# A change to a kernel

A Trainium2 kernel in raw Bass. Each change is traced through the code before it is run; then its result is given, and at the end why.

## The inputs

From the reference program:

~~~python
kernel_name = 'mk_rec_standalone_d1_rec_r8_857b22'
~~~

The reference program's inputs, by name, type and shape:

~~~text
r_x: int32 [1024, 100]
L0_rec_W1: float32 [256, 5000]
L0_rec_b1: float32 [256]
L0_rec_W2: float32 [625, 256]
L0_rec_b2: float32 [625]
~~~

## The kernel

This version passes the check below.

~~~python
import concourse.bass as bass
import concourse.mybir as mybir
from contextlib import ExitStack
BATCH, IDS, N_IDS, D, CLASSES = 1024, 100, 5000, 256, 625
P = 128
LO = 128
LO_BITS = 7
HI = -(-N_IDS // LO)
ROUND = 1.5 * 2 ** 23
TILE = 128
TILES = BATCH // TILE
BANK = 512
D_HALVES = D // P
CUT = min(CLASSES, BANK)
BANKS_OF_CLASSES = ((0, CUT), (CUT, CLASSES))
LAST_PIECES = ((CUT, CLASSES), (0, CUT // 2), (CUT // 2, CUT))
COUNT_SLOTS = 3
STEPS = [(burst + lo, burst + hi) for burst in range(0, TILE, 32) for lo, hi in ((0, 11), (11, 22), (22, 32))]
COUNT_STEPS = len(STEPS)
BURSTS = COUNT_STEPS // COUNT_SLOTS
FIRST_BLOCKS = [(0, 32), (32, 64), (64, 96), (96, 118), (118, 128)]
BLOCKS = [(0, 64), (64, 96), (96, 128)]
CHUNKS = 10
CHUNK_HI = HI // CHUNKS
WHOLE_CHUNKS = [9]
LEFT = N_IDS - (HI - 1) * LO
LEFT_TILES = range(1, TILES - 1)
HI_BEFORE = [19, 26, 30, 34]
WARM_UP = 14
KEEP_WARM = 8
assert len(HI_BEFORE) == BURSTS and TILES % 2 == 0
assert LEFT == 8 and CHUNK_HI * CHUNKS == HI and 11 * HI <= BANK
def blocks_of(t):
    return FIRST_BLOCKS if t == 0 else BLOCKS
def blocks_until(t, row):
    earlier = sum(len(blocks_of(u)) for u in range(t))
    return earlier + 1 + [lo <= row < hi for lo, hi in blocks_of(t)].index(True)
def recommender(nc, ids, w1, b1, w2, b2, out):
    f32, f32r, bf16, i32 = mybir.dt.float32, mybir.dt.float32r, mybir.dt.bfloat16, mybir.dt.int32
    ALU, ACT = mybir.AluOpType, mybir.ActivationFunctionType
    with ExitStack() as ctx:
        def sb(name, shape, dt):
            return ctx.enter_context(nc.sbuf_tensor(name, shape, dt))
        def sem(name):
            return ctx.enter_context(nc.semaphore(name))
        ids_i = sb("ids_i", [IDS, BATCH], i32)
        lows_i = sb("lows_i", [IDS, TILE], i32)
        lows = sb("lows", [IDS, BATCH, 2], bf16)
        highs = sb("highs", [IDS, BATCH, 2], bf16)
        digit = sb("digit", [P, LO], bf16)
        hot = sb("hot", [IDS, TILE, LO + HI], bf16)
        bits = sb("bits", [P, 2, HI, TILE], f32r)
        with nc.sbuf_tensor("w1_place", [P, HI, 2, D], f32) as w1_place:
            w1_s = w1_place[:, :, 1, :]
        w_parts = sb("w_parts", [P, HI, 2, D], f32r)
        w2_s = sb("w2_s", [P, D_HALVES, CLASSES], f32)
        b1_s = sb("b1_s", [P, D_HALVES], f32)
        b2_s = sb("b2_s", [P, CLASSES], f32)
        ident = sb("ident", [P, P], f32)
        h_high = sb("h_high", [TILE, D], f32)
        h = sb("h", [TILE, D], f32)
        hT = sb("hT", [P, 2, D_HALVES, TILE], f32)
        y = sb("y", [TILE, 2, CLASSES], f32)
        w_left = sb("w_left", [TILE, LEFT, D], f32)
        left_bits = sb("left_bits", [TILE, 2, LEFT], f32)
        left_terms = sb("left_terms", [TILE, LEFT, D], f32)
        g_x, g_shift, g_id, g_part, g_high, g_whole, g_low = [left_terms[0:IDS, n, 0:TILE] for n in range(7)]
        left_dram = nc.dram_tensor("left_dram", (LEFT, TILE), f32).ap()
        counts = ctx.enter_context(nc.psum_tensor("counts", [P, COUNT_SLOTS, BANK], f32))
        digit_bank = ctx.enter_context(nc.psum_tensor("digit_bank", [P, BANK], f32))
        digit_psum = digit_bank[:, 0:LO // 2].bitcast(bf16)
        wrap_psum = digit_bank[0:IDS, TILE:2 * TILE]
        id_psum = digit_bank[0:IDS, 2 * TILE:3 * TILE].bitcast(i32)
        acc = ctx.enter_context(nc.psum_tensor("acc", [TILE, 2 * BANK], f32))
        fin = ctx.enter_context(nc.psum_tensor("fin", [P, 2 * BANK], f32))
        hT_psum = [acc[:, half * BANK:half * BANK + D].rearrange("p (c b) -> p c b", c=D_HALVES)
                   for half in range(2)]
        ids_landed = [sem(f"ids_landed{n}") for n in range(2)]
        small_landed = sem("small_landed")
        w_landed = [sem(f"w_landed{c}") for c in range(CHUNKS)]
        const_made = sem("const_made")
        vec_chain = sem("vec_chain")
        digit_in_psum = sem("digit_in_psum")
        digits_int = sem("digits_int")
        g_widened = sem("g_widened")
        g_chain = sem("g_chain")
        g_digits = sem("g_digits")
        lows_first = sem("lows_first")
        highs_first = sem("highs_first")
        digits_ready = sem("digits_ready")
        w_high_ready = sem("w_high_ready")
        w_low_ready = sem("w_low_ready")
        w1_used = sem("w1_used")
        hot_ready = sem("hot_ready")
        counted = sem("counted")
        bits_ready = sem("bits_ready")
        acc_ready = sem("acc_ready")
        h_high_ready = sem("h_high_ready")
        h_ready = sem("h_ready")
        hT_in_psum = sem("hT_in_psum")
        hT_half_ready = sem("hT_half_ready")
        hT_ready = sem("hT_ready")
        fin_ready = sem("fin_ready")
        y_ready = sem("y_ready")
        w_left_landed = sem("w_left_landed")
        left_stored = sem("left_stored")
        left_landed = [sem(f"left_landed{half}") for half in range(2)]
        left_multiplied = sem("left_multiplied")
        left_chain = sem("left_chain")
        left_added = sem("left_added")
        y_stored = [sem(f"y_stored{half}") for half in range(2)]
        pieces = [(0, 2 * TILE), (2 * TILE, BATCH)]
        def rows_of(t):
            return slice(t * TILE, (t + 1) * TILE)
        def chunk(c):
            return slice(c * CHUNK_HI, (c + 1) * CHUNK_HI)
        def widen(copy, to, ints, t):
            return copy(to[:, rows_of(t), :], ints.unsqueeze(2).broadcast_to([IDS, TILE, 2]))
        block = ctx.enter_context(nc.Block())
        @block.sync
        def _(sp):
            for c in range(CHUNKS):
                if c in (0, 4):
                    lo, hi = pieces[c // 4]
                    sp.dma_start(ids_i[:, lo:hi], ids[:, lo:hi]).then_inc(ids_landed[c // 4], 16)
                sp.dma_start(w1_s[:, chunk(c), :], w1[:, chunk(c), :]).then_inc(w_landed[c], 16)
            sp.dma_start(w2_s[:, :, :], w2).then_inc(small_landed, 16)
            sp.dma_start(b1_s[:, :], b1).then_inc(small_landed, 16)
            sp.dma_start(b2_s[:, :], b2.broadcast_to([P, CLASSES])).then_inc(small_landed, 16)
            def store(t, lo=0, hi=CLASSES):
                sp.dma_start(out[rows_of(t), lo:hi], y[:, t % 2, lo:hi]).then_inc(y_stored[t % 2], 16)
            def turn_left_bits(t):
                sp.wait_ge(bits_ready, (t + 1) * COUNT_STEPS)
                sp.dma_start(left_dram[:, :], bits[0:LEFT, t % 2, HI - 1, :].bitcast(f32)).then_inc(left_stored, 16)
                n = LEFT_TILES.index(t)
                sp.wait_ge(left_stored, 16 * (n + 1))
                if t - 2 in LEFT_TILES:
                    sp.wait_ge(left_multiplied, n - 1)
                sp.dma_start(left_bits[:, t % 2, :], left_dram.rearrange("l b -> b l"), allow_slow_non_contiguous=True)                    .then_inc(left_landed[t % 2], 16)
                sp.wait_ge(left_landed[t % 2], 16 * (n // 2 + 1))
            turn_left_bits(1)
            for t in range(TILES - 1):
                sp.wait_ge(y_ready, t + 1)
                store(t)
                if t + 2 in LEFT_TILES:
                    turn_left_bits(t + 2)
            for n in (0, 2):
                sp.wait_ge(y_ready, TILES + n)
                store(TILES - 1, *LAST_PIECES[n])
            sp.wait_ge(y_stored[0], 16 * (TILES // 2))
            sp.wait_ge(y_stored[1], 16 * (TILES // 2 + 2))
        @block.gpsimd
        def _(pool):
            nc.gpsimd.iota(digit[:, :], pattern=[[1, LO]], base=0, channel_multiplier=0,
                           allow_small_or_imprecise_dtypes=True).then_inc(const_made, 1)
            nc.gpsimd.memset(ident[:, :], 0.0).then_inc(const_made, 1)
            pool.wait_ge(const_made, 2)
            nc.gpsimd.affine_select(out=ident[:, :], in_=ident[:, :], compare_op=ALU.not_equal, fill=1.0,
                                    base=0, pattern=[[-1, P]], channel_multiplier=1).then_inc(const_made, 1)
            def split_low(c):
                pool.wait_ge(w_high_ready, c + 1)
                if c in WHOLE_CHUNKS:
                    pool.wait_ge(w1_used, WHOLE_CHUNKS.index(c) + 1)
                nc.gpsimd.tensor_tensor(w_parts[:, chunk(c), 1, :], w1_s[:, chunk(c), :],
                                        w_parts[:, chunk(c), 0, :].bitcast(f32), ALU.subtract)\
                    .then_inc(w_low_ready, 1)
            pool.wait_ge(lows_first, 1)
            pool.wait_ge(g_widened, 1)
            nc.gpsimd.tensor_scalar(g_shift, g_x, 0.0, float(N_IDS + 1), ALU.is_lt, ALU.mult).then_inc(g_chain, 1)
            pool.wait_ge(g_chain, 1)
            nc.gpsimd.tensor_tensor(g_id, g_x, g_shift, ALU.add).then_inc(g_chain, 1)
            pool.wait_ge(g_chain, 2)
            nc.gpsimd.tensor_scalar(g_part, g_id, (LO - 1) / 2, 1 / LO, ALU.subtract, ALU.mult)\
                .then_inc(g_chain, 1)
            pool.wait_ge(g_chain, 3)
            nc.gpsimd.tensor_scalar(g_high, g_part, ROUND, ROUND, ALU.add, ALU.subtract).then_inc(g_chain, 1)
            pool.wait_ge(g_chain, 4)
            nc.gpsimd.tensor_scalar(g_whole, g_high, float(LO), None, ALU.mult).then_inc(g_chain, 1)
            pool.wait_ge(g_chain, 5)
            nc.gpsimd.tensor_tensor(g_low, g_id, g_whole, ALU.subtract).then_inc(g_digits, 1)
            for c in range(CHUNKS):
                split_low(c)
            def sum_left(t):
                n = LEFT_TILES.index(t)
                pool.wait_ge(left_landed[t % 2], 16 * (n // 2 + 1))
                if n > 0:
                    pool.wait_ge(left_added, n)
                nc.gpsimd.tensor_tensor(
                    left_terms[:, :, :], w_left[:, :, :],
                    left_bits[:, t % 2, :].unsqueeze(2).broadcast_to([TILE, LEFT, D]), ALU.mult)\
                    .then_inc(left_multiplied, 1)
                pool.wait_ge(left_multiplied, n + 1)
                for m, many in enumerate((4, 2, 1)):
                    nc.gpsimd.tensor_tensor(left_terms[:, 0:many, :], left_terms[:, 0:many, :],
                                            left_terms[:, many:2 * many, :], ALU.add).then_inc(left_chain, 1)
                    pool.wait_ge(left_chain, 3 * n + m + 1)
            def add_left(t):
                pool.wait_ge(h_high_ready, t + 1)
                nc.gpsimd.tensor_tensor(h_high[:, :], h_high[:, :], left_terms[:, 0, :], ALU.add).then_inc(left_added, 1)
            pool.wait_ge(w_left_landed, LEFT // 2 * 16)
            for t in LEFT_TILES:
                sum_left(t)
                add_left(t)
        @block.vector
        def _(dve):
            def cut(t, wrap, x_new, low, high):
                x = ids_i[:, rows_of(t)]
                cuts = t if t == 0 else t - 1
                if cuts > 0:
                    dve.wait_ge(digits_int, cuts)
                nc.vector.tensor_scalar(wrap, x, 0.0, float(N_IDS + 1), ALU.is_lt, ALU.mult).then_inc(vec_chain, 1)
                dve.wait_ge(vec_chain, 3 * cuts + 1)
                nc.vector.tensor_tensor(x_new, x, wrap, ALU.add).then_inc(vec_chain, 1)
                dve.wait_ge(vec_chain, 3 * cuts + 2)
                nc.vector.tensor_scalar(low, x_new, LO - 1, None, ALU.bitwise_and).then_inc(vec_chain, 1)
                nc.vector.tensor_scalar(high, x_new, LO_BITS, None, ALU.arith_shift_right).then_inc(digits_int, 1)
            def cut_past_gpsimd(t):
                cut(t, wrap_psum, id_psum, lows_i[:, :], ids_i[:, rows_of(t)])
            def one_hot(t, n):
                lo, hi = blocks_of(t)[n]
                if t > 0:
                    if n == 0:
                        dve.wait_ge(digits_ready, t)
                    dve.wait_ge(counted, (t - 1) * COUNT_STEPS + hi // 32 * COUNT_SLOTS)
                rows = slice(t * TILE + lo, t * TILE + hi)
                for digits, at, width in ((lows, 0, LO), (highs, LO, HI)):
                    if t == 0 and n == 0 and digits is highs:
                        dve.wait_ge(highs_first, 1)
                    last = nc.vector.tensor_tensor(
                        hot[:, lo:hi, at:at + width].rearrange("m b (v w) -> m b v w", w=2),
                        digits[:, rows, :].unsqueeze(2).broadcast_to([IDS, hi - lo, width // 2, 2]),
                        digit_psum[0:IDS, 0:width].rearrange("m (v w) -> m v w", w=2).unsqueeze(1)
                        .broadcast_to([IDS, hi - lo, width // 2, 2]), ALU.is_equal)
                last.then_inc(hot_ready, 1)
            def add_halves(t):
                half = t % 2
                if t in LEFT_TILES:
                    dve.wait_ge(left_added, LEFT_TILES.index(t) + 1)
                else:
                    dve.wait_ge(h_high_ready, t + 1)
                if t > 0:
                    dve.wait_ge(hT_in_psum, t)
                nc.vector.tensor_tensor(h[:, :], acc[:, half * BANK + D:half * BANK + 2 * D], h_high[:, :], ALU.add)\
                    .then_inc(h_ready, 1)
            def finish(t):
                dve.wait_ge(fin_ready, t + 1)
                if t >= 2:
                    dve.wait_ge(y_stored[t % 2], (t // 2) * 16)
                nc.vector.tensor_tensor(y[:, t % 2, :], fin[:, 0:CLASSES], b2_s[:, :], ALU.add)\
                    .then_inc(y_ready, 1)
            dve.wait_ge(const_made, 1)
            nc.vector.tensor_copy(digit_bank[:, 0:LO // 2].bitcast(i32), digit[:, :].bitcast(i32))\
                .then_inc(digit_in_psum, 1)
            dve.wait_ge(ids_landed[0], 16)
            first_low, first_high = lows_i[:, :], ids_i[:, rows_of(0)]
            cut(0, first_low.bitcast(f32), first_high, first_low, first_high)
            dve.wait_ge(digit_in_psum, 1)
            dve.wait_ge(vec_chain, 3)
            widen(nc.vector.tensor_copy, lows, first_low, 0).then_inc(lows_first, 1)
            dve.wait_ge(lows_first, 1)
            for n in range(len(FIRST_BLOCKS)):
                one_hot(0, n)
            one_hot(1, 0)
            one_hot(1, 1)
            dve.wait_ge(ids_landed[1], 16)
            cut_past_gpsimd(2)
            one_hot(1, 2)
            dve.wait_ge(small_landed, 3 * 16)
            for t in range(TILES - 1):
                if t + 2 < TILES:
                    one_hot(t + 2, 0)
                add_halves(t)
                if t + 3 < TILES:
                    cut_past_gpsimd(t + 3)
                if t + 2 < TILES:
                    one_hot(t + 2, 1)
                    one_hot(t + 2, 2)
                    finish(t)
            add_halves(TILES - 1)
            finish(TILES - 2)
            dve.wait_ge(y_stored[1], (TILES // 2 - 1) * 16)
            for n, (lo, hi) in enumerate(LAST_PIECES):
                dve.wait_ge(fin_ready, TILES + n)
                nc.vector.tensor_tensor(y[:, 1, lo:hi], counts[:, n, 0:hi - lo], b2_s[:, lo:hi], ALU.add)\
                    .then_inc(y_ready, 1)
        @block.scalar
        def _(act):
            def widen_tile(t):
                copy = lambda to, ints: nc.scalar.activation(to, ints, ACT.Copy)
                if t == 1:
                    act.wait_ge(g_digits, 1)
                    widen(copy, lows, g_low, t)
                    widen(copy, highs, g_high, t).then_inc(digits_ready, 1)
                    return
                act.wait_ge(digits_int, max(t, 1))
                if t > 0:
                    widen(copy, lows, lows_i[:, :], t)
                widen(copy, highs, ids_i[:, rows_of(t)], t).then_inc(highs_first if t == 0 else digits_ready, 1)
            def split_high(c):
                act.wait_ge(w_landed[c], 16)
                nc.scalar.activation(w_parts[:, chunk(c), 0, :], w1_s[:, chunk(c), :], ACT.Copy)\
                    .then_inc(w_high_ready, 1)
            def to_bits(t, step):
                lo, hi = STEPS[step]
                act.wait_ge(counted, t * COUNT_STEPS + step + 1)
                if step == 0 and t >= 2:
                    act.wait_ge(acc_ready, t - 1)
                    if t - 2 in LEFT_TILES:
                        act.wait_ge(left_landed[t % 2], 16 * (LEFT_TILES.index(t - 2) // 2 + 1))
                nc.scalar.activation(
                    bits[:, t % 2, :, lo:hi],
                    counts[:, step % COUNT_SLOTS, 0:(hi - lo) * HI].rearrange("p (b k) -> p k b", k=HI),
                    ACT.Sign).then_inc(bits_ready, 1)
            def take_high(t):
                act.wait_ge(acc_ready, t + 1)
                if t > 0:
                    act.wait_ge(h_ready, t)
                nc.scalar.activation(h_high[:, :], acc[:, t % 2 * BANK:t % 2 * BANK + D], ACT.Copy)\
                    .then_inc(h_high_ready, 1)
            def take_hT(t):
                act.wait_ge(hT_in_psum, t + 1)
                for c in range(D_HALVES):
                    last = nc.scalar.activation(hT[:, t % 2, c, :], hT_psum[t % 2][:, c, :], ACT.Identity,
                                                bias=b1_s[:, c:c + 1])
                    if t == TILES - 1 and c == 0:
                        last.then_inc(hT_half_ready, 1)
                last.then_inc(hT_ready, 1)
            def burst_to_bits(t, burst):
                for step in range(burst * COUNT_SLOTS, (burst + 1) * COUNT_SLOTS):
                    to_bits(t, step)
            def load_left(n):
                nc.scalar.dma_start(w_left[:, n:n + 2, :], w1[n:n + 2, HI - 1:HI, :].rearrange("l o d -> o l d")
                                    .broadcast_to([TILE, 2, D])).then_inc(w_left_landed, 16)
            act.wait_ge(ids_landed[0], 16)
            nc.scalar.activation(g_x, ids_i[:, rows_of(1)], ACT.Copy).then_inc(g_widened, 1)
            widen_tile(0)
            split_high(0)
            split_high(1)
            widen_tile(1)
            burst_to_bits(0, 0)
            split_high(2)
            burst_to_bits(0, 1)
            split_high(3)
            burst_to_bits(0, 2)
            burst_to_bits(0, 3)
            split_high(4)
            for c in range(5, CHUNKS - 1):
                split_high(c)
            burst_to_bits(1, 0)
            load_left(0)
            split_high(CHUNKS - 1)
            load_left(2)
            burst_to_bits(1, 1)
            load_left(4)
            widen_tile(2)
            burst_to_bits(1, 2)
            load_left(6)
            burst_to_bits(1, 3)
            act.wait_ge(small_landed, 3 * 16)
            for t in range(TILES):
                take_high(t)
                for burst in range(BURSTS):
                    if t + 2 < TILES:
                        burst_to_bits(t + 2, burst)
                    if burst == 0:
                        take_hT(t)
                    if burst == 1 and t + 3 < TILES:
                        widen_tile(t + 3)
            lo, hi = LAST_PIECES[1]
            act.wait_ge(y_ready, TILES + 1)
            nc.scalar.dma_start(out[rows_of(TILES - 1), lo:hi], y[:, 1, lo:hi]).then_inc(y_stored[1], 16)
        @block.tensor
        def _(pe):
            def count(t, burst):
                made = 0
                for step in range(burst * COUNT_SLOTS, (burst + 1) * COUNT_SLOTS):
                    if blocks_until(t, STEPS[step][1] - 1) > made:
                        made = blocks_until(t, STEPS[step][1] - 1)
                        pe.wait_ge(hot_ready, made)
                    if t * COUNT_STEPS + step >= COUNT_SLOTS:
                        pe.wait_ge(bits_ready, t * COUNT_STEPS + step - COUNT_SLOTS + 1)
                    lo, hi = STEPS[step]
                    for r in range(lo, hi):
                        last = nc.tensor.matmul(counts[:, step % COUNT_SLOTS, (r - lo) * HI:(r - lo + 1) * HI],
                                                hot[:, r, 0:LO], hot[:, r, LO:LO + HI], start=True, stop=True)
                    last.then_inc(counted, 1)
            def keep_warm(times):
                for _ in range(times):
                    nc.tensor.matmul(fin[:, 0:P], ident[:, :], ident[:, :], start=True, stop=True)
            def first_layer(t, lo, hi):
                half = t % 2
                if lo == 0:
                    pe.wait_ge(bits_ready, (t + 1) * COUNT_STEPS)
                    if t >= 2:
                        pe.wait_ge(h_ready, t - 1)
                end = HI - 1 if t in LEFT_TILES else HI
                for k in range(lo, min(hi, end)):
                    if t == 1 and k % CHUNK_HI == 0:
                        pe.wait_ge(w_low_ready, k // CHUNK_HI + 1)
                    last = nc.tensor.matmul(acc[:, half * BANK:(half + 1) * BANK], bits[:, half, k, :],
                                            w_parts[:, k].rearrange("p x d -> p (x d)"),
                                            start=(k == 0), stop=(k == end - 1))
                if hi == HI:
                    last.then_inc(acc_ready, 1)
            def first_tile(c, last_one=False):
                for k in range(c * CHUNK_HI, (c + 1) * CHUNK_HI):
                    if c in WHOLE_CHUNKS:
                        if k % CHUNK_HI == 0:
                            pe.wait_ge(w_landed[c], 16)
                        last = nc.tensor.matmul(acc[:, 0:D], bits[:, 0, k, :].bitcast(f32), w1_s[:, k, :],
                                                start=False, stop=False)
                    else:
                        if k % CHUNK_HI == 0:
                            pe.wait_ge(w_low_ready, c + 1)
                        last = nc.tensor.matmul(acc[:, 0:BANK], bits[:, 0, k, :],
                                                w_parts[:, k].rearrange("p x d -> p (x d)"), start=(k == 0),
                                                stop=(last_one and (k + 1) % CHUNK_HI == 0))
                if c in WHOLE_CHUNKS:
                    last.then_inc(w1_used, 1)
                elif last_one:
                    last.then_inc(acc_ready, 1)
            def transpose_h(t):
                pe.wait_ge(h_ready, t + 1)
                for c in range(D_HALVES):
                    last = nc.tensor.transpose(hT_psum[t % 2][:, c, :], h[:, c * P:(c + 1) * P], ident[:, :])
                last.then_inc(hT_in_psum, 1)
            def products(t, part, c):
                lo, hi = BANKS_OF_CLASSES[part]
                return nc.tensor.matmul(fin[:, lo:hi], hT[:, t % 2, c, :], w2_s[:, c, lo:hi],
                                        start=(c == 0), stop=(c == D_HALVES - 1))
            def last_products(n, c):
                lo, hi = LAST_PIECES[n]
                return nc.tensor.matmul(counts[:, n, 0:hi - lo], hT[:, 1, c, :], w2_s[:, c, lo:hi],
                                        start=(c == 0), stop=(c == D_HALVES - 1))
            def second_layer(t):
                pe.wait_ge(hT_ready, t + 1)
                if t > 0:
                    pe.wait_ge(y_ready, t)
                for part in range(2):
                    for c in range(D_HALVES):
                        last = products(t, part, c)
                last.then_inc(fin_ready, 1)
            pe.wait_ge(const_made, 3)
            keep_warm(WARM_UP)
            for burst in range(BURSTS):
                count(0, burst)
                if burst < BURSTS - 1:
                    keep_warm(KEEP_WARM)
            pe.wait_ge(bits_ready, COUNT_STEPS)
            for c in range(5):
                first_tile(c)
            count(1, 0)
            first_tile(9)
            count(1, 1)
            first_tile(5)
            count(1, 2)
            first_tile(6)
            first_tile(7)
            count(1, 3)
            first_tile(8, last_one=True)
            pe.wait_ge(small_landed, 3 * 16)
            for t in range(TILES - 2):
                done = 0
                for n, before in enumerate(HI_BEFORE):
                    first_layer(t + 1, done, before)
                    done = before
                    if n == 1:
                        second_layer(t)
                    count(t + 2, n)
                    if n == 0:
                        transpose_h(t)
                first_layer(t + 1, done, HI)
            t = TILES - 2
            first_layer(t + 1, 0, HI_BEFORE[1])
            transpose_h(t)
            first_layer(t + 1, HI_BEFORE[1], HI)
            pe.wait_ge(hT_ready, TILES - 1)
            pe.wait_ge(y_ready, TILES - 2)
            products(t, 1, 0)
            products(t, 1, 1)
            products(t, 0, 0)
            transpose_h(TILES - 1)
            products(t, 0, 1).then_inc(fin_ready, 1)
            pe.wait_ge(hT_half_ready, 1)
            for n in range(len(LAST_PIECES)):
                last_products(n, 0)
            pe.wait_ge(hT_ready, TILES)
            for n in range(len(LAST_PIECES)):
                last_products(n, 1).then_inc(fin_ready, 1)
def kernel(r_x, L0_rec_W1, L0_rec_b1, L0_rec_W2, L0_rec_b2):
    import numpy as np
    import concourse.bacc as bacc
    from concourse.bass_utils import run_bass_kernel_spmd
    w1 = np.zeros((HI * LO, D), np.float32)
    w1[:N_IDS] = np.asarray(L0_rec_W1).T
    arrays = {
        "ids": np.ascontiguousarray(np.asarray(r_x).T),
        "w1": np.ascontiguousarray(w1.reshape(HI, LO, D).transpose(1, 0, 2)),
        "b1": np.ascontiguousarray(np.asarray(L0_rec_b1).reshape(D_HALVES, P).T),
        "w2": np.ascontiguousarray(np.asarray(L0_rec_W2).T.reshape(D_HALVES, P, CLASSES).transpose(1, 0, 2)),
        "b2": np.ascontiguousarray(np.asarray(L0_rec_b2).reshape(1, CLASSES)),
    }
    nc = bacc.Bacc("TRN2", target_bir_lowering=False, num_devices=1)
    drams = [nc.dram_tensor(name, a.shape, mybir.dt.from_np(a.dtype), kind="ExternalInput").ap()
             for name, a in arrays.items()]
    out = nc.dram_tensor("out", (BATCH, CLASSES), mybir.dt.float32, kind="ExternalOutput").ap()
    recommender(nc, *drams, out)
    return run_bass_kernel_spmd(nc, [arrays], core_ids=[0]).results[0]["out"]
~~~

## The check

Each version is built for the chip and then run in the instruction-level simulator with its race detector on. The run must end, and the outputs must be finite and agree with the reference within bounds. A version can fail by a data race, a semaphore race, a deadlock, NaN or inf, wrong values, a read of memory that it has not written, or a refusal by the build. The simulator fills memory that was never written with NaN and refuses most reads of bytes that still belong to an earlier tile.

## Change 1, to the kernel above

~~~diff
--- before.py
+++ after.py
@@ -14,24 +14,35 @@
 CUT = min(CLASSES, BANK)
 BANKS_OF_CLASSES = ((0, CUT), (CUT, CLASSES))
 LAST_PIECES = ((CUT, CLASSES), (0, CUT // 2), (CUT // 2, CUT))
-COUNT_SLOTS = 3
-STEPS = [(burst + lo, burst + hi) for burst in range(0, TILE, 32) for lo, hi in ((0, 11), (11, 22), (22, 32))]
-COUNT_STEPS = len(STEPS)
-BURSTS = COUNT_STEPS // COUNT_SLOTS
+COUNT_SLOTS = 4
+SHORT_STEPS, LONG_STEPS = [0, 11, 22, 32], [0, 11, 22, 33, 44, 54, 64]
+def burst_from(row, ends):
+    return [(row + lo, row + hi) for lo, hi in zip(ends, ends[1:])]
+EARLY_BURSTS = [burst_from(row, SHORT_STEPS) for row in range(0, TILE, 32)]
+SECOND_BURSTS = [burst_from(0, LONG_STEPS), burst_from(64, SHORT_STEPS), burst_from(96, SHORT_STEPS)]
+BURSTS = [burst_from(row, LONG_STEPS) for row in (0, 64)]
 FIRST_BLOCKS = [(0, 32), (32, 64), (64, 96), (96, 118), (118, 128)]
-BLOCKS = [(0, 64), (64, 96), (96, 128)]
+SECOND_BLOCKS = [(0, 64), (64, 96), (96, 128)]
+BLOCKS = [(0, 64), (64, 128)]
 CHUNKS = 10
 CHUNK_HI = HI // CHUNKS
 WHOLE_CHUNKS = [9]
 LEFT = N_IDS - (HI - 1) * LO
-LEFT_TILES = range(1, TILES - 1)
-HI_BEFORE = [19, 26, 30, 34]
+LEFT_TILES = range(1, TILES)
+HI_BEFORE = [15, 31]
 WARM_UP = 14
-KEEP_WARM = 8
-assert len(HI_BEFORE) == BURSTS and TILES % 2 == 0
+KEEP_WARM = [8, 8, 5]
+assert len(HI_BEFORE) == len(BURSTS) and TILES % 2 == 0
 assert LEFT == 8 and CHUNK_HI * CHUNKS == HI and 11 * HI <= BANK
 def blocks_of(t):
-    return FIRST_BLOCKS if t == 0 else BLOCKS
+    return (FIRST_BLOCKS, SECOND_BLOCKS)[t] if t < 2 else BLOCKS
+def bursts_of(t):
+    return (EARLY_BURSTS, SECOND_BURSTS)[t] if t < 2 else BURSTS
+def steps_of(t):
+    return [step for burst in bursts_of(t) for step in burst]
+def steps_until(t, row=TILE - 1):
+    earlier = sum(len(steps_of(u)) for u in range(t))
+    return earlier + 1 + [lo <= row < hi for lo, hi in steps_of(t)].index(True)
 def blocks_until(t, row):
     earlier = sum(len(blocks_of(u)) for u in range(t))
     return earlier + 1 + [lo <= row < hi for lo, hi in blocks_of(t)].index(True)
@@ -72,7 +83,10 @@
         wrap_psum = digit_bank[0:IDS, TILE:2 * TILE]
         id_psum = digit_bank[0:IDS, 2 * TILE:3 * TILE].bitcast(i32)
         acc = ctx.enter_context(nc.psum_tensor("acc", [TILE, 2 * BANK], f32))
-        fin = ctx.enter_context(nc.psum_tensor("fin", [P, 2 * BANK], f32))
+        fin = ctx.enter_context(nc.psum_tensor("fin", [P, BANK], f32))
+        def products_psum(t, part):
+            lo, hi = BANKS_OF_CLASSES[part]
+            return fin[:, lo:hi] if part == 0 else acc[:, t % 2 * BANK + D:t % 2 * BANK + D + hi - lo]
         hT_psum = [acc[:, half * BANK:half * BANK + D].rearrange("p (c b) -> p c b", c=D_HALVES)
                    for half in range(2)]
         ids_landed = [sem(f"ids_landed{n}") for n in range(2)]
@@ -108,6 +122,7 @@
         left_multiplied = sem("left_multiplied")
         left_chain = sem("left_chain")
         left_added = sem("left_added")
+        last_left = sem("last_left")
         y_stored = [sem(f"y_stored{half}") for half in range(2)]
         pieces = [(0, 2 * TILE), (2 * TILE, BATCH)]
         def rows_of(t):
@@ -130,11 +145,11 @@
             def store(t, lo=0, hi=CLASSES):
                 sp.dma_start(out[rows_of(t), lo:hi], y[:, t % 2, lo:hi]).then_inc(y_stored[t % 2], 16)
             def turn_left_bits(t):
-                sp.wait_ge(bits_ready, (t + 1) * COUNT_STEPS)
+                sp.wait_ge(bits_ready, steps_until(t))
                 sp.dma_start(left_dram[:, :], bits[0:LEFT, t % 2, HI - 1, :].bitcast(f32)).then_inc(left_stored, 16)
                 n = LEFT_TILES.index(t)
                 sp.wait_ge(left_stored, 16 * (n + 1))
-                if t - 2 in LEFT_TILES:
+                if n >= 2:
                     sp.wait_ge(left_multiplied, n - 1)
                 sp.dma_start(left_bits[:, t % 2, :], left_dram.rearrange("l b -> b l"), allow_slow_non_contiguous=True)                    .then_inc(left_landed[t % 2], 16)
                 sp.wait_ge(left_landed[t % 2], 16 * (n // 2 + 1))
@@ -198,7 +213,7 @@
                 pool.wait_ge(h_high_ready, t + 1)
                 nc.gpsimd.tensor_tensor(h_high[:, :], h_high[:, :], left_terms[:, 0, :], ALU.add).then_inc(left_added, 1)
             pool.wait_ge(w_left_landed, LEFT // 2 * 16)
-            for t in LEFT_TILES:
+            for t in LEFT_TILES[:-1]:
                 sum_left(t)
                 add_left(t)
         @block.vector
@@ -221,7 +236,7 @@
                 if t > 0:
                     if n == 0:
                         dve.wait_ge(digits_ready, t)
-                    dve.wait_ge(counted, (t - 1) * COUNT_STEPS + hi // 32 * COUNT_SLOTS)
+                    dve.wait_ge(counted, steps_until(t - 1, hi - 1))
                 rows = slice(t * TILE + lo, t * TILE + hi)
                 for digits, at, width in ((lows, 0, LO), (highs, LO, HI)):
                     if t == 0 and n == 0 and digits is highs:
@@ -232,6 +247,25 @@
                         digit_psum[0:IDS, 0:width].rearrange("m (v w) -> m v w", w=2).unsqueeze(1)
                         .broadcast_to([IDS, hi - lo, width // 2, 2]), ALU.is_equal)
                 last.then_inc(hot_ready, 1)
+            def add_last_halves(t):
+                dve.wait_ge(left_added, len(LEFT_TILES) - 1)
+                dve.wait_ge(left_landed[t % 2], 16 * ((len(LEFT_TILES) + 1) // 2))
+                nc.vector.tensor_tensor(
+                    left_terms[:, :, :], w_left[:, :, :],
+                    left_bits[:, t % 2, :].unsqueeze(2).broadcast_to([TILE, LEFT, D]), ALU.mult).then_inc(last_left, 1)
+                for m, many in enumerate((4, 2, 1)):
+                    dve.wait_ge(last_left, m + 1)
+                    nc.vector.tensor_tensor(left_terms[:, 0:many, :], left_terms[:, 0:many, :],
+                                            left_terms[:, many:2 * many, :], ALU.add).then_inc(last_left, 1)
+                dve.wait_ge(last_left, 4)
+                dve.wait_ge(acc_ready, t + 1)
+                low = t % 2 * BANK + D
+                nc.vector.tensor_tensor(left_terms[:, 1, :], acc[:, low:low + D], left_terms[:, 0, :], ALU.add)\
+                    .then_inc(last_left, 1)
+                dve.wait_ge(last_left, 5)
+                dve.wait_ge(h_high_ready, t + 1)
+                dve.wait_ge(hT_in_psum, t)
+                nc.vector.tensor_tensor(h[:, :], left_terms[:, 1, :], h_high[:, :], ALU.add).then_inc(h_ready, 1)
             def add_halves(t):
                 half = t % 2
                 if t in LEFT_TILES:
@@ -246,8 +280,9 @@
                 dve.wait_ge(fin_ready, t + 1)
                 if t >= 2:
                     dve.wait_ge(y_stored[t % 2], (t // 2) * 16)
-                nc.vector.tensor_tensor(y[:, t % 2, :], fin[:, 0:CLASSES], b2_s[:, :], ALU.add)\
-                    .then_inc(y_ready, 1)
+                for part, (lo, hi) in enumerate(BANKS_OF_CLASSES):
+                    last = nc.vector.tensor_tensor(y[:, t % 2, lo:hi], products_psum(t, part), b2_s[:, lo:hi], ALU.add)
+                last.then_inc(y_ready, 1)
             dve.wait_ge(const_made, 1)
             nc.vector.tensor_copy(digit_bank[:, 0:LO // 2].bitcast(i32), digit[:, :].bitcast(i32))\
                 .then_inc(digit_in_psum, 1)
@@ -274,9 +309,8 @@
                     cut_past_gpsimd(t + 3)
                 if t + 2 < TILES:
                     one_hot(t + 2, 1)
-                    one_hot(t + 2, 2)
                     finish(t)
-            add_halves(TILES - 1)
+            add_last_halves(TILES - 1)
             finish(TILES - 2)
             dve.wait_ge(y_stored[1], (TILES // 2 - 1) * 16)
             for n, (lo, hi) in enumerate(LAST_PIECES):
@@ -300,16 +334,15 @@
                 act.wait_ge(w_landed[c], 16)
                 nc.scalar.activation(w_parts[:, chunk(c), 0, :], w1_s[:, chunk(c), :], ACT.Copy)\
                     .then_inc(w_high_ready, 1)
-            def to_bits(t, step):
-                lo, hi = STEPS[step]
-                act.wait_ge(counted, t * COUNT_STEPS + step + 1)
-                if step == 0 and t >= 2:
+            def to_bits(t, lo, hi):
+                act.wait_ge(counted, steps_until(t, lo))
+                if lo == 0 and t >= 2:
                     act.wait_ge(acc_ready, t - 1)
                     if t - 2 in LEFT_TILES:
                         act.wait_ge(left_landed[t % 2], 16 * (LEFT_TILES.index(t - 2) // 2 + 1))
                 nc.scalar.activation(
                     bits[:, t % 2, :, lo:hi],
-                    counts[:, step % COUNT_SLOTS, 0:(hi - lo) * HI].rearrange("p (b k) -> p k b", k=HI),
+                    counts[:, (steps_until(t, lo) - 1) % COUNT_SLOTS, 0:(hi - lo) * HI].rearrange("p (b k) -> p k b", k=HI),
                     ACT.Sign).then_inc(bits_ready, 1)
             def take_high(t):
                 act.wait_ge(acc_ready, t + 1)
@@ -326,8 +359,8 @@
                         last.then_inc(hT_half_ready, 1)
                 last.then_inc(hT_ready, 1)
             def burst_to_bits(t, burst):
-                for step in range(burst * COUNT_SLOTS, (burst + 1) * COUNT_SLOTS):
-                    to_bits(t, step)
+                for lo, hi in bursts_of(t)[burst]:
+                    to_bits(t, lo, hi)
             def load_left(n):
                 nc.scalar.dma_start(w_left[:, n:n + 2, :], w1[n:n + 2, HI - 1:HI, :].rearrange("l o d -> o l d")
                                     .broadcast_to([TILE, 2, D])).then_inc(w_left_landed, 16)
@@ -341,9 +374,9 @@
             split_high(2)
             burst_to_bits(0, 1)
             split_high(3)
+            split_high(4)
             burst_to_bits(0, 2)
             burst_to_bits(0, 3)
-            split_high(4)
             for c in range(5, CHUNKS - 1):
                 split_high(c)
             burst_to_bits(1, 0)
@@ -353,18 +386,17 @@
             burst_to_bits(1, 1)
             load_left(4)
             widen_tile(2)
+            load_left(6)
             burst_to_bits(1, 2)
-            load_left(6)
-            burst_to_bits(1, 3)
             act.wait_ge(small_landed, 3 * 16)
             for t in range(TILES):
                 take_high(t)
-                for burst in range(BURSTS):
+                for burst in range(len(BURSTS)):
                     if t + 2 < TILES:
                         burst_to_bits(t + 2, burst)
                     if burst == 0:
                         take_hT(t)
-                    if burst == 1 and t + 3 < TILES:
+                    if burst == 0 and t + 3 < TILES:
                         widen_tile(t + 3)
             lo, hi = LAST_PIECES[1]
             act.wait_ge(y_ready, TILES + 1)
@@ -373,13 +405,13 @@
         def _(pe):
             def count(t, burst):
                 made = 0
-                for step in range(burst * COUNT_SLOTS, (burst + 1) * COUNT_SLOTS):
-                    if blocks_until(t, STEPS[step][1] - 1) > made:
-                        made = blocks_until(t, STEPS[step][1] - 1)
+                for lo, hi in bursts_of(t)[burst]:
+                    if blocks_until(t, hi - 1) > made:
+                        made = blocks_until(t, hi - 1)
                         pe.wait_ge(hot_ready, made)
-                    if t * COUNT_STEPS + step >= COUNT_SLOTS:
-                        pe.wait_ge(bits_ready, t * COUNT_STEPS + step - COUNT_SLOTS + 1)
-                    lo, hi = STEPS[step]
+                    step = steps_until(t, lo) - 1
+                    if step >= COUNT_SLOTS:
+                        pe.wait_ge(bits_ready, step - COUNT_SLOTS + 1)
                     for r in range(lo, hi):
                         last = nc.tensor.matmul(counts[:, step % COUNT_SLOTS, (r - lo) * HI:(r - lo + 1) * HI],
                                                 hot[:, r, 0:LO], hot[:, r, LO:LO + HI], start=True, stop=True)
@@ -390,9 +422,10 @@
             def first_layer(t, lo, hi):
                 half = t % 2
                 if lo == 0:
-                    pe.wait_ge(bits_ready, (t + 1) * COUNT_STEPS)
+                    pe.wait_ge(bits_ready, steps_until(t))
                     if t >= 2:
                         pe.wait_ge(h_ready, t - 1)
+                        pe.wait_ge(y_ready, t - 1)
                 end = HI - 1 if t in LEFT_TILES else HI
                 for k in range(lo, min(hi, end)):
                     if t == 1 and k % CHUNK_HI == 0:
@@ -426,7 +459,7 @@
                 last.then_inc(hT_in_psum, 1)
             def products(t, part, c):
                 lo, hi = BANKS_OF_CLASSES[part]
-                return nc.tensor.matmul(fin[:, lo:hi], hT[:, t % 2, c, :], w2_s[:, c, lo:hi],
+                return nc.tensor.matmul(products_psum(t, part), hT[:, t % 2, c, :], w2_s[:, c, lo:hi],
                                         start=(c == 0), stop=(c == D_HALVES - 1))
             def last_products(n, c):
                 lo, hi = LAST_PIECES[n]
@@ -442,21 +475,20 @@
                 last.then_inc(fin_ready, 1)
             pe.wait_ge(const_made, 3)
             keep_warm(WARM_UP)
-            for burst in range(BURSTS):
+            for burst in range(len(EARLY_BURSTS)):
                 count(0, burst)
-                if burst < BURSTS - 1:
-                    keep_warm(KEEP_WARM)
-            pe.wait_ge(bits_ready, COUNT_STEPS)
+                if burst < len(EARLY_BURSTS) - 1:
+                    keep_warm(KEEP_WARM[burst])
+            pe.wait_ge(bits_ready, steps_until(0))
             for c in range(5):
                 first_tile(c)
             count(1, 0)
             first_tile(9)
+            first_tile(5)
             count(1, 1)
-            first_tile(5)
-            count(1, 2)
             first_tile(6)
             first_tile(7)
-            count(1, 3)
+            count(1, 2)
             first_tile(8, last_one=True)
             pe.wait_ge(small_landed, 3 * 16)
             for t in range(TILES - 2):
@@ -471,9 +503,9 @@
                         transpose_h(t)
                 first_layer(t + 1, done, HI)
             t = TILES - 2
-            first_layer(t + 1, 0, HI_BEFORE[1])
+            first_layer(t + 1, 0, HI // 2)
             transpose_h(t)
-            first_layer(t + 1, HI_BEFORE[1], HI)
+            first_layer(t + 1, HI // 2, HI)
             pe.wait_ge(hT_ready, TILES - 1)
             pe.wait_ge(y_ready, TILES - 2)
             products(t, 1, 0)
~~~

### Trace

1. The diff in order.
- Constants: `COUNT_SLOTS` 3 to 4. Bursts become per-tile lists, tiles from 2 on use two blocks and two bursts, `LEFT_TILES` becomes 1..7, and `steps_until` replaces step arithmetic.
- PSUM: `fin` shrinks to one bank; part 1 of the products moves to `acc[:, t%2*BANK+D : +113]`.
- Semaphore `last_left` is new. SP waits `steps_until(t)` and gains `turn_left_bits(7)`.
- Pool runs `LEFT_TILES[:-1]`.
- Vector: `one_hot` wait, new `add_last_halves`, `finish` in two parts.
- Scalar: `to_bits` indexing; `split_high(4)`, `load_left(6)` and `widen_tile` move.
- Tensor: `count` indexing, `y_ready` wait in `first_layer`, `keep_warm` counts, order in the prologue, and the last split at `HI // 2`.

2. PSUM space: counts 4 banks, `digit_bank` 1, `acc` 2, `fin` 1, in all 8. The Trainium skill's PSUM page gives 8 banks of 2 KiB, so it fits exactly. Part 1 ends at column 256+113=369 of its bank, so no matmul crosses a bank.

3. Step counts. Tile 0: 4×3=12. Tile 1: 6+3+3=12. Later tiles: 6+6=12. `steps_until(2, 0)` is 25, so step 24 uses slot 0 on both `count` and `to_bits`. Widest step: 11×40=440 columns. `count` waits `bits_ready >= step - 3`: step 4 waits 1, step 24 waits 21, step 95 waits 92. ScalarE makes bits in the same order, so each wait names the slot's previous reader.

4. Can a six-step burst starve on four slots? `count(1, 0)` covers steps 12..17; step 17 waits 14, which needs two conversions of that burst. ScalarE reaches `burst_to_bits(1, 0)` after `split_high(5..8)`, which wait only for `w_landed`. In the main loop `count(t+2, 0)` needs ScalarE past `take_high(t)`, which waits `acc_ready >= t+1` and `h_ready >= t`, both produced earlier. No cycle.

5. Prologue order. `first_tile(5)` now precedes `count(1, 1)` and waits `w_low_ready >= 6`. Pool's `split_low(5)` needs `w_high_ready >= 6`, which ScalarE supplies before `burst_to_bits(1, 0)`. `split_low(9)` waits `w1_used`, incremented by `first_tile(9)` with no pool dependence other than earlier pool work. `split_high(4)` still raises `w_high_ready` in chunk order. The four `load_left` calls still total 64.

6. One-hot blocks: totals 5, 8, 10 and on. `blocks_until(2, 10)` is 9, met by `one_hot(2, 0)`; rows 64..127 need 10. `one_hot(2, 0)` waits `counted >= steps_until(1, 63)` = 18, which is the end of `count(1, 0)`. `one_hot(3, 0)` waits 30, the end of `count(2, 0)`. `one_hot(3, 1)` waits 36. The old rows are consumed before overwriting.

7. Moving `widen_tile(t+3)`: it waits `digits_int >= t+3`. VectorE's `cut_past_gpsimd(t+3)` comes after `add_halves(t)`, and ScalarE has already done `take_hT(t)`, which itself needed `h_ready >= t+1`. So VectorE is past `add_halves(t)`, and the cut follows without a wait on ScalarE beyond `digits_ready` of tile t+2. Its `lows_i` overwrite follows `one_hot(t+2, 0)`, which waited for that widening.

8. Part 1 in `acc`. At tile t, its bank first held the accumulator, then `hT_psum`. `second_layer(t)` waits `hT_ready >= t+1`, so ScalarE has read the transpose, and VectorE read the low half before `h_ready >= t+1`, on which the transpose waited. The open group then is `first_layer(t+1)`, in the other bank. Thus the new `start=True` clears no live bits.

9. Is part 1 overwritten before `finish(t)` reads it? `first_layer(t+2)` waits `pe.wait_ge(y_ready, t - 1)` in its own index, that is t+1, after `finish(t)`. For first_layer(2) it is 1, for first_layer(7) it is 6. `y_ready` is raised by the second part, after the first on VectorE; the Trainium skill calls that queue strict FIFO, with a DRAIN after every op. `finish(0)` follows `one_hot(2, 1)`, whose `counted >= 24` is already met, and `fin_ready >= 1`, raised before `count(2, 1)`. No cycle.

10. Tile 7's left rows. SP at t=5 waits `y_ready >= 6`, stores, then runs `turn_left_bits(7)`: n=6, `left_stored >= 112`, `left_multiplied >= 5`. The latter means tile 5's multiply (n=4), the last reader of `left_bits` half 1, is done. `left_landed[1]` reaches 64 after tiles 1, 3, 5, 7. VectorE waits 16×((7+1)//2)=64. It agrees.

11. `add_last_halves(7)` buffers. `left_added >= 6` follows pool's `add_left(6)`, so pool is finished with `left_terms`, and `w_left` was waited for by pool before that. `last_left`: multiply 1, additions to 2, 3, 4, then the accumulator addition to 5; waits 1, 2, 3, 4, 5 match. Row 1 is rewritten only after the final tree addition read it. `h_high` holds tile 7's high half after `h_high_ready >= 8`; pool no longer writes it. Each `tensor_tensor` has at most one PSUM input. `h` waits `hT_in_psum >= 7`, from `transpose_h(6)`.

12. `first_layer(7)`: k 0..19, then 20..38 with `end` 39, `stop` at 38, and `acc_ready` becomes 8 since `hi == HI`. Row group 39 is supplied by the left sum, so the value is complete.

13. Tail cycle? `transpose_h(7)` waits `h_ready >= 8`; `add_last_halves` waits `acc_ready >= 8`, `h_high_ready >= 8`, both before it in PE and ScalarE order. Then `products(6, 0, 1)` raises `fin_ready` to 7 and `finish(6)` reads `fin` and `acc` bank 0. `transpose_h(7)` writes bank 1. Last pieces use counts banks 0..2, whose readers finished at `bits_ready >= 96`. `y_stored[1]` ends at 6×16. No cycle.

14. Does the new early read collide? After `acc_ready >= 8`, VectorE reads `acc[:, low:low + D]` while ScalarE's `take_high(7)` reads columns 512..767: both in `acc` bank 1, unordered, since the `h_high_ready` wait comes after the read. The Trainium skill's PSUM page says simultaneous reads by two engines raise `PSUM_COLLISION` on the chip. Both are reads, of disjoint columns, so no bytes race; whether the simulator's detector counts read against read in one bank is not settled by the printed lines. This is the one exposed place.

15. Weighing. Buffers, counts, slots and waits all close. The riskiest new access by reuse, part 1 in `acc`, is closed by `pe.wait_ge(y_ready, t - 1)`. The remaining risk is the paired bank 1 reads of step 14, a hazard on silicon that writes nothing. The forecast is a pass, with a bank conflict as the main alternative.

Verdict before the run: it passes the check (chance of passing: 73 in 100).

### Result

The version failed with a data race.

~~~text
PsumBankConflict: PSUM bank conflict (core 0): Activation READ(acc) and the earlier DVE READ(acc) both use PSUM bank 6, partitions 0-31, and nothing orders them: the earlier instruction is DVE instruction #94 and engine Activation is only synchronized with DVE instructions through #89.
Prior Instruction I-416 : DVE TensorTensor wait:S[acc_ready]>=8 out=[dt.float32@left_terms_set+256:[[2048, 128], [1, 256]]] in=[dt.float32@acc_set+768:[[1024, 128], [1, 256]], dt.float32@left_terms_set:[[2048, 128], [1, 256]]] op=AluOpType.add  update:S[last_left]++1
Current Instruction I-730 : ACT Activation wait:S[h_ready]>=7 out=[dt.float32@h_high_set:[[256, 128], [1, 256]]] in=[dt.float32@acc_set+512:[[1024, 128], [1, 256]], 0, 1, 0] func=ActivationFunctionType.Copy  update:S[h_high_ready]++1
~~~

## Trying a fix

Step 14 found this fault: I-416 is the VectorE read at acc+768, after acc_ready 8; I-730 is take_high(7) reading acc+512, both in PSUM bank 6. The cure is to put the h_high_ready wait before I-416, since take_high signals when its read ends.

~~~diff
--- before.py
+++ after.py
@@ -260,9 +260,9 @@
                 dve.wait_ge(last_left, 4)
                 dve.wait_ge(acc_ready, t + 1)
+                dve.wait_ge(h_high_ready, t + 1)
                 low = t % 2 * BANK + D
                 nc.vector.tensor_tensor(left_terms[:, 1, :], acc[:, low:low + D], left_terms[:, 0, :], ALU.add)\
                     .then_inc(last_left, 1)
                 dve.wait_ge(last_left, 5)
-                dve.wait_ge(h_high_ready, t + 1)
                 dve.wait_ge(hT_in_psum, t)
                 nc.vector.tensor_tensor(h[:, :], left_terms[:, 1, :], h_high[:, :], ALU.add).then_inc(h_ready, 1)
~~~

VectorE reads bank 6 only after take_high(7) has completed; ScalarE's next access there, take_hT(7), needs transpose_h(7) and thus h_ready 8. take_high(7) waits for h_ready 7, already raised by add_halves(6), so the moved wait closes no cycle. Counts are unchanged. finish(t) is fenced from other accesses to its acc bank by fin_ready and y_ready. The residual risk is a later fault that this stop hid, in the tail. Chance of passing: 90 in 100.

The patched version passed the check.

The pass confirms that the moved wait ends the PSUM conflict and exposes no second fault in the simulator; the patched version was not run on a chip. It cures the fault: `take_high(7)` must complete before VectorE reads `acc`. It gives up only the overlap of that addition with ScalarE's read, and keeps `add_last_halves` and tile 7 in `LEFT_TILES`. The `acc_ready` wait beside it is now implied.

## Why change 1 failed

The deciding rule is on the Trainium skill's PSUM page: two engines may not access one PSUM bank in the same quadrant at once, reads against reads included.

Before the change, tile 7 went through `add_halves(TILES - 1)`, where `dve.wait_ge(h_high_ready, t + 1)` stands ahead of the read of `acc`.

A chip would be exposed too: that page reports ScalarE and VectorE reads colliding even at disjoint columns, with readers mostly getting wrong data. One semaphore value releases both reads, so overlap is likely (not run).

The trace in hindsight. Step 14 found the pair, the bank and the missing order, then gave them up. It wrote that the reads are "of disjoint columns, so no bytes race" and left open whether the detector counts them; step 15 called this "a hazard on silicon that writes nothing" and forecast a pass.

The PSUM page it cited already says that read against read collides, that disjoint columns do not help, and that colliding readers mostly return wrong data. So harm does not need a write.

The printed code gave a second sign: `add_halves` reaches its `acc` read only after `h_high_ready`, directly or through `left_added`, whose increments follow pool's own `h_high_ready` wait. For tile 7 the change put that guard behind the read, and the patched version puts it back in front.

Step 15's claim that the counts and buffers close holds; its forecast gave too little weight to the order that step 14 had found missing.

To carry over. Two accesses by different engines to one PSUM bank and quadrant conflict unless something orders them, and this includes two reads at disjoint columns. When a change moves such an access ahead of a wait, check that another wait still orders the pair.
